# A change to a kernel

A Trainium2 kernel in Tile for eight cores. Each change is traced through the code before it is run; then its result is given, and at the end why.

## The inputs

From the reference program:

~~~python
kernel_name = 'mk_decoder_postln_d1_seqx_r4_360cb6'
~~~

The reference program's inputs, by name, type and shape, before any split over the cores:

~~~text
x: bfloat16 [16, 256, 512]
ctx_2048: bfloat16 [16, 256, 512]
mask_Bx1x2048_fk1: bfloat16 [16, 1, 512]
L0_attn_W_in_states: bfloat16 [1024, 512]
L0_attn_W_in_gates: bfloat16 [1024, 512]
L0_attn_conv_w: bfloat16 [1024, 4]
L0_attn_conv_b: bfloat16 [1024]
L0_attn_W_dt: bfloat16 [128, 1024]
L0_attn_W_b: bfloat16 [16, 1024]
L0_attn_W_c: bfloat16 [16, 1024]
L0_attn_W_dtproj: bfloat16 [1024, 128]
L0_attn_b_dtproj: bfloat16 [1024]
L0_attn_A_log: bfloat16 [1024, 16]
L0_attn_D: bfloat16 [1024]
L0_attn_W_out: bfloat16 [512, 1024]
L0_xattn_Wq: bfloat16 [256, 256]
L0_xattn_bq: bfloat16 [256]
L0_xattn_Wk: bfloat16 [256, 256]
L0_xattn_bk: bfloat16 [256]
L0_xattn_Wv: bfloat16 [256, 256]
L0_xattn_bv: bfloat16 [256]
L0_ffn_w_gate_up: bfloat16 [4096, 512]
L0_ffn_w_down: bfloat16 [512, 2048]
~~~

## The kernel

This version passes the check below.

~~~python
import contextlib
import numpy as np
import concourse.bass as bass
import concourse.tile as tile
from concourse import mybir
AF = mybir.ActivationFunctionType
ALU = mybir.AluOpType
AX = mybir.AxisListType
BF = mybir.dt.bfloat16
F16 = mybir.dt.float16
F32 = mybir.dt.float32
F32R = mybir.dt.float32r
GROUP = [list(range(8))]
ALL = ("core_a", "core_b", "hbm")
def input_shard_spec():
    return {
        "x": (ALL, None, None),
        "ctx_2048": (ALL, None, None),
        "mask_Bx1x2048_fk1": (ALL, None, None),
        "L0_attn_W_in_gates": (ALL, None),
        "L0_attn_W_out": (None, ALL),
        "L0_ffn_w_gate_up": (ALL, None),
        "L0_ffn_w_down": (None, ALL),
    }
def kernel(tc, ins, outs):
    nc = tc.nc
    V, S, G, T = nc.vector, nc.scalar, nc.gpsimd, nc.tensor
    out = outs[0]
    es = contextlib.ExitStack()
    with es:
        cst = es.enter_context(tc.sbuf_pool(name="cst", bufs=1))
        act = es.enter_context(tc.sbuf_pool(name="act", bufs=1))
        wrk = es.enter_context(tc.sbuf_pool(name="wrk", bufs=2))
        base = es
        psB = base.enter_context(tc.psum_pool(name="psB", bufs=2))
        psY = base.enter_context(tc.psum_pool(name="psY", bufs=1))
        late = contextlib.ExitStack()
        psG = late.enter_context(tc.psum_pool(name="psG", bufs=5))
        def gen():
            return psG.tile([128, 512], F32, name="g", tag="g")
        def genb():
            return psG.tile([128, 1024], BF, name="gb", tag="g")
        def behind(ins, prev):
            tc.add_manual_dep(ins.ins, prev.ins.name, mybir.DependencyInfo(mybir.DependencyClass.NoSync, mybir.DependencyReason.DATA),
                              reason="order")
        rows = cst.tile([64, 128], BF, name="rows")
        V.memset(rows[:], 0.0)
        zero = wrk.tile([128, 512], BF, name="zero", tag="u")
        V.memset(zero[:], 0.0)
        xt = [act.tile([128, 2, 512], BF, name=f"x{b}", tag=f"x{b}") for b in range(2)]
        nc.sync.dma_start(out=xt[0][:], in_=ins["x"][0].rearrange("(j p) f -> p j f", p=128))
        winn = act.tile([128, 8, 512], BF, name="winn", tag="dB1")
        for h in range(2):
            nc.scalar.dma_start(
                out=winn[:, 4 * h:4 * h + 4, :],
                in_=ins["L0_attn_W_in_states"][512 * h:512 * h + 512, :].rearrange("(j p) f -> p j f", p=128))
        convw = cst.tile([128, 8, 4], BF, name="convw")
        nc.sync.dma_start(out=convw[:], in_=ins["L0_attn_conv_w"].rearrange("(j p) k -> p j k", p=128))
        def rowload(r0, n, ap):
            nc.sync.dma_start(out=rows[r0:r0 + n, :], in_=ap)
        rowload(0, 8, ins["L0_attn_conv_b"].rearrange("(r c) -> r c", c=128))
        rowload(8, 8, ins["L0_attn_b_dtproj"].rearrange("(r c) -> r c", c=128))
        rowload(16, 8, ins["L0_attn_D"].rearrange("(r c) -> r c", c=128))
        rowload(24, 2, ins["L0_xattn_bq"].rearrange("(r c) -> r c", c=128))
        rowload(26, 2, ins["L0_xattn_bk"].rearrange("(r c) -> r c", c=128))
        rowload(32, 8, ins["mask_Bx1x2048_fk1"].rearrange("b o (r c) -> (b o r) c", c=128))
        wdtn = act.tile([128, 1024], BF, name="wdtn", tag="wdtn")
        nc.sync.dma_start(out=wdtn[:], in_=ins["L0_attn_W_dt"][:, :])
        wbcn = act.tile([32, 1024], BF, name="wbcn", tag="wbcn")
        nc.sync.dma_start(out=wbcn[0:16, :], in_=ins["L0_attn_W_b"][:, :])
        nc.sync.dma_start(out=wbcn[16:32, :], in_=ins["L0_attn_W_c"][:, :])
        wdpn = act.tile([128, 8, 128], BF, name="wdpn", tag="wdpn")
        nc.sync.dma_start(out=wdpn[:], in_=ins["L0_attn_W_dtproj"].rearrange("(j p) r -> p j r", p=128))
        alog = cst.tile([128, 8, 16], BF, name="alog")
        nc.sync.dma_start(out=alog[:], in_=ins["L0_attn_A_log"].rearrange("(j p) n -> p j n", p=128))
        gatn = act.tile([128, 512], BF, name="gatn", tag="gatn")
        nc.gpsimd.dma_start(out=gatn[:], in_=ins["L0_attn_W_in_gates"][:, :])
        outn = act.tile([128, 4, 128], BF, name="outn")
        nc.gpsimd.dma_start(out=outn[:], in_=ins["L0_attn_W_out"].rearrange("(j p) d -> p j d", p=128))
        gupn = act.tile([128, 4, 512], BF, name="gupn", tag="dt1")
        nc.gpsimd.dma_start(out=gupn[:], in_=ins["L0_ffn_w_gate_up"].rearrange("(j p) c -> p j c", p=128))
        dwnn = act.tile([128, 4, 256], BF, name="dwnn", tag="uT1")
        nc.gpsimd.dma_start(out=dwnn[:], in_=ins["L0_ffn_w_down"].rearrange("(j p) f -> p j f", p=128))
        qkvn = act.tile([128, 3, 2, 256], BF, name="qkvn", tag="z")
        for i, nm in enumerate(("Wq", "Wk", "Wv")):
            nc.gpsimd.dma_start(out=qkvn[:, i], in_=ins["L0_xattn_" + nm].rearrange("(j p) c -> p j c", p=128))
        bvr = cst.tile([1, 256], BF, name="bvr")
        nc.gpsimd.dma_start(out=bvr[:], in_=ins["L0_xattn_bv"].rearrange("(o c) -> o c", o=1))
        ctxt = [act.tile([128, 2, 512], BF, name=f"ctx{b}", tag=f"ctx{b}") for b in range(2)]
        for b in range(2):
            nc.sync.dma_start(out=ctxt[b][:], in_=ins["ctx_2048"][b].rearrange("(j p) f -> p j f", p=128))
        nc.sync.dma_start(out=xt[1][:], in_=ins["x"][1].rearrange("(j p) f -> p j f", p=128))
        ident = cst.tile([128, 128], BF, name="ident")
        G.memset(ident[:], 0.0)
        G.affine_select(out=ident[:], in_=ident[:], compare_op=ALU.not_equal, fill=1.0, base=0, pattern=[[-1, 128]], channel_multiplier=1)
        identh = cst.tile([128, 128], F16, name="identh")
        V.tensor_copy(identh[:], ident[:])
        mhalf = cst.tile([128, 1], F32, name="mhalf")
        V.memset(mhalf[:], -0.5)
        oneb = cst.tile([1, 128], BF, name="oneb")
        V.memset(oneb[:], 1.0)
        par = cst.tile([128, 2], F32, name="par")
        V.tensor_reduce(par[:, 0:1], ident[:].rearrange("p (a two s) -> p two a s", two=2, s=16)[:, 0], AX.XY, ALU.add)
        V.tensor_reduce(par[:, 1:2], ident[:].rearrange("p (a two s) -> p two a s", two=2, s=16)[:, 1], AX.XY, ALU.add)
        warm = gen()
        for _ in range(8):
            T.matmul(warm[:], zero[:, 0:128], zero[:], start=True, stop=True)
        spare = cst.tile([1, 2], F32, name="spare")
        S.activation(spare[:, 0:1], zero[0:1, 0:1], AF.Silu)
        eng = [0]
        def evict(o, i):
            eng[0] += 1
            if eng[0] % 2:
                V.tensor_copy(o, i)
            else:
                S.copy(o, i)
        def xT_of(b, ev):
            xT = wrk.tile([128, 4, 256], BF, name="xT", tag="xT")
            p = genb()
            for k in range(4):
                for j in range(2):
                    T.transpose(p[:, k * 256 + j * 128:k * 256 + j * 128 + 128], xt[b][:, j, k * 128:(k + 1) * 128], ident[:])
            ev(xT[:].rearrange("p k l -> p (k l)"), p[:])
            return xT
        xT0 = xT_of(0, evict)
        winT = act.tile([128, 4, 8, 128], BF, name="winT", tag="winT")
        cwf = cst.tile([128, 8, 4], F32, name="cwf")
        V.tensor_copy(cwf[:], convw[:])
        diagW = act.tile([128, 8, 4, 128], F32R, name="diagW", tag="diagW")
        for h in range(2):
            for k2 in range(2):
                p = genb()
                for kk in range(2):
                    for dt in range(4):
                        T.transpose(p[:, kk * 512 + dt * 128:kk * 512 + dt * 128 + 128],
                                    winn[:, 4 * h + dt, (2 * k2 + kk) * 128:(2 * k2 + kk + 1) * 128], ident[:])
                evict(winT[:, 2 * k2:2 * k2 + 2, 4 * h:4 * h + 4, :].rearrange("p k a b -> p k (a b)"), p[:].rearrange("p (k x) -> p k x", k=2))
        rpb = psG.tile([128, 64], BF, name="rpb", tag="g")
        T.transpose(rpb[:], rows[:], ident[:64, :64])
        cols = cst.tile([128, 64], F32, name="cols")
        V.tensor_copy(cols[:], rpb[:])
        for dt in range(8):
            for k in range(4):
                (V if dt < 5 else G).tensor_scalar(diagW[:, dt, k, :], ident[:], cwf[:, dt, k:k + 1], None, ALU.mult)
        wdtT = act.tile([128, 8, 128], F32R, name="wdtT", tag="wdtT")
        wbcT = cst.tile([128, 8, 32], F32R, name="wbcT")
        wdpT = act.tile([128, 8, 128], F32R, name="wdpT", tag="wdpT")
        negA = cst.tile([128, 8, 16], F32, name="negA")
        diagD = cst.tile([128, 8, 128], BF, name="diagD")
        bkm = cst.tile([128, 2, 2], F32, name="bkm")
        def small_weights():
            p = genb()
            for dt in range(8):
                T.transpose(p[:, dt * 128:dt * 128 + 128], wdtn[:, dt * 128:dt * 128 + 128], ident[:])
            evict(wdtT[:].rearrange("p a b -> p (a b)"), p[:])
            p = genb()
            for dt in range(8):
                T.transpose(p[:, dt * 32:dt * 32 + 32], wbcn[:, dt * 128:dt * 128 + 128], ident[:32, :32])
            evict(wbcT[:].rearrange("p a b -> p (a b)"), p[:, 0:256])
            p = genb()
            for dt in range(8):
                T.transpose(p[:, dt * 128:dt * 128 + 128], wdpn[:, dt, :], ident[:])
            evict(wdpT[:].rearrange("p a b -> p (a b)"), p[:])
        NA = 4
        abuf = [cst.tile([128, 2, 256], F32, name=f"abuf{i}") for i in range(NA)]
        for a in abuf:
            G.memset(a[:, :, 0:1], 0.0)
        acnt = [0]
        cbd = [nc.dram_tensor(f"c_rows{b}", [16, 256], BF) for b in range(2)]
        F, GS = {}, {}
        def front(b, xT, ev, between=None):
            hs = act.tile([128, 8, 256], BF, name=f"hs{b}", tag=f"hs{b}")
            hsf = act.tile([128, 8, 256], F32R, name=f"hsf{b}", tag="hf", bufs=2)
            hps = {}
            def proj(d2):
                hp = wrk.tile([128, 2, 259], F32R, name="hp", tag="hp", bufs=3)
                V.memset(hp[:, :, 0:3].bitcast(F32), 0.0)
                p = gen()
                for h in range(2):
                    for k in range(4):
                        T.matmul(p[:, h * 256:h * 256 + 256], winT[:, k, 2 * d2 + h, :], xT[:, k, :], start=k == 0, stop=k == 3)
                ev(hp[:, :, 3:259], p[:].rearrange("p (a l) -> p a l", a=2))
                hps[d2] = hp
            def conv(d2):
                hp = hps[d2]
                p = gen()
                for h in range(2):
                    for k in range(4):
                        T.matmul(p[:, h * 256:h * 256 + 256], diagW[:, 2 * d2 + h, k, :], hp[:, h, k:k + 256], start=k == 0, stop=k == 3)
                hps[d2] = p
            def silu(d2):
                p = hps[d2]
                for h in range(2):
                    dt = 2 * d2 + h
                    S.activation(hsf[:, dt, :], p[:, h * 256:h * 256 + 256], AF.Silu, bias=cols[:, dt:dt + 1])
            def contract(d2):
                for k in (2 * d2, 2 * d2 + 1):
                    T.matmul(pts[:, 0:256], wdtT[:, k, :], hsf[:, k, :], start=k == 0, stop=k == 7)
                    T.matmul(pbc[0:32, 0:256], wbcT[:, k, :], hsf[:, k, :], start=k == 0, stop=k == 7)
            def narrow(d2):
                G.tensor_copy(hs[:, 2 * d2:2 * d2 + 2, :], hsf[:, 2 * d2:2 * d2 + 2, :].bitcast(F32))
            proj(0)
            yield
            for d2 in range(4):
                if d2 < 3:
                    proj(d2 + 1)
                if d2 == 1 and between:
                    between()
                conv(d2)
                if b == 0:
                    silu(d2)
                    narrow(d2)
                    if d2 == 1:
                        pts, pbc = [psB.tile([128, 512], F32, name=nm, tag="dbu") for nm in ("pts", "pbc")]
                        contract(0)
                    if d2:
                        contract(d2)
                yield
            if b:
                for d2 in range(4):
                    silu(d2)
                for _ in gates(b, xT):
                    pass
                yield
                pts, pbc = gen(), gen()
                for d2 in range(4):
                    narrow(d2)
                    contract(d2)
                    yield
            p = pts
            tsb = wrk.tile([128, 256], F32R, name="tsb", tag="tsb", bufs=1)
            ev(tsb[:], p[:, 0:256])
            BC = wrk.tile([32, 256], BF, name="BC", tag="BC", bufs=1)
            ev(BC[:], pbc[0:32, 0:256])
            nc.sync.dma_start(out=cbd[b][:, :], in_=BC[16:32, :])
            Cb = act.tile([128, 16, 256], BF, name=f"Cb{b}", tag=f"Cb{b}")
            nc.sync.dma_start(out=Cb[:].rearrange("p n l -> p (n l)"),
                              in_=cbd[b][:, :].rearrange("n l -> (n l)").unsqueeze(0).to_broadcast([128, 4096]))
            pt = genb()
            for j in range(2):
                T.transpose(pt[:, j * 16:j * 16 + 16], BC[0:16, j * 128:j * 128 + 128], ident[0:16, 0:16])
            BT = wrk.tile([128, 2, 16], BF, name="BT", tag="BT", bufs=1)
            ev(BT[:].rearrange("p a b -> p (a b)"), pt[:, 0:32])
            yield
            dtf = act.tile([128, 8, 256], BF, name=f"dt{b}", tag=f"dt{b}")
            zp = []
            for d2 in range(4):
                p = gen()
                for h in range(2):
                    T.matmul(p[:, h * 256:h * 256 + 256], wdpT[:, 2 * d2 + h, :], tsb[:], start=True, stop=True)
                zp.append(p)
            for d2 in range(4):
                for h in range(2):
                    dt = 2 * d2 + h
                    sp = S.activation(dtf[:, dt, :], zp[d2][:, h * 256:h * 256 + 256], AF.Softplus, bias=cols[:, 8 + dt:9 + dt])
            if b == 0:
                behind(S.activation(negA[:], alog[:], AF.Exp), sp)
                V.tensor_scalar(negA[:], negA[:], -1.0, None, ALU.mult)
            yield
            dB = act.tile([128, 2, 16, 128], BF, name=f"dB{b}", tag=f"dB{b}")
            uT = act.tile([128, 2, 8, 128], BF, name=f"uT{b}", tag=f"uT{b}")
            for q in range(4):
                for j in range(2):
                    (G if b or q > 1 else V).tensor_tensor(dB[:, j, 4 * q:4 * q + 4], ident[:].unsqueeze(1).to_broadcast([128, 4, 128]),
                                    BT[:, j, 4 * q:4 * q + 4].unsqueeze(2).to_broadcast([128, 4, 128]), ALU.mult)
                u = wrk.tile([128, 2, 256], BF, name="u", tag="u")
                V.tensor_tensor(u[:], dtf[:, 2 * q:2 * q + 2, :], hs[:, 2 * q:2 * q + 2, :], ALU.mult)
                p = genb()
                for j in range(2):
                    for h in range(2):
                        T.transpose(p[:, j * 256 + h * 128:j * 256 + h * 128 + 128], u[:, h, j * 128:j * 128 + 128], ident[:])
                ev(uT[:, :, 2 * q:2 * q + 2, :].rearrange("p j a d -> p j (a d)"), p[:, 0:512].rearrange("p (j x) -> p j x", j=2))
                yield
            F[b] = [hs, dtf, dB, Cb, uT]
        def gates(b, xT):
            gs = act.tile([128, 8, 256], BF, name=f"gs{b}", tag=f"gs{b}")
            GS[b] = gs
            for d2 in range(4):
                p = gen()
                for h in range(2):
                    for k in range(4):
                        T.matmul(p[:, h * 256:h * 256 + 256], gatT[:, 2 * d2 + h, k, :], xT[:, k, :], start=k == 0, stop=k == 3)
                o = gs[:, 2 * d2:2 * d2 + 2, :].rearrange("p a l -> p (a l)")
                if b:
                    S.activation(o, p[:], AF.Silu)
                else:
                    th = wrk.tile([128, 512], BF, name="th", tag="u")
                    S.activation(th[:], p[:], AF.Tanh, scale=0.5)
                    V.scalar_tensor_tensor(o, th[:], 1.0, p[:], ALU.add, ALU.mult)
                yield
        gat_all = cst.tile([128, 8, 1024], BF, name="gat_all")
        gatT = gat_all[:, :, 0:512].rearrange("p r (k d) -> p r k d", k=4)
        outT = gat_all[:, :, 512:1024]
        ffn_d = nc.dram_tensor("ffn_gathered", [8, 128, 3072], BF)
        FW = {}
        def load_ffn_weights():
            gup, dwn = [], []
            for r, tag in enumerate(("dt0", "hs0", "uT0", "gs0")):
                t = act.tile([128, 4, 512], BF, name=f"gup{r}", tag=tag)
                nc.sync.dma_start(out=t[:].rearrange("p a b -> p (a b)"), in_=ffn_d[r, :, 0:2048])
                gup.append(t[:])
            for r, tag in ((4, "dB0"), (6, "Cb0")):
                t = act.tile([128, 2, 4, 512], BF, name=f"gup{r}", tag=tag)
                nc.sync.dma_start(out=t[:].rearrange("p r a b -> p r (a b)"), in_=ffn_d[r:r + 2, :, 0:2048].rearrange("r p f -> p r f"))
                gup += [t[:, 0], t[:, 1]]
            t = act.tile([128, 8, 2, 512], BF, name="dwn", tag="diagW")
            nc.sync.dma_start(out=t[:].rearrange("p r a b -> p r (a b)"), in_=ffn_d[:, :, 2048:3072].rearrange("r p f -> p r f"))
            FW["gup"], FW["dwn"] = gup, [t[:, i] for i in range(8)]
        def gather(dst, src, pattern="R p f -> S p R f"):
            with tc.collective(replica_groups=GROUP, shared_outs=[dst], sems=1) as cc:
                (recv,) = cc.sems
                cc.remote_dma_broadcast_einops(dst, src, remote_sem=recv, repeat=pattern)
                cc.wait_inc(recv, 16, acquire=[dst])
        def prep1():
            mine = act.tile([128, 1024], BF, name="mine1", tag="gs1")
            p = genb()
            for k in range(4):
                T.transpose(p[:, k * 128:k * 128 + 128], gatn[:, k * 128:k * 128 + 128], ident[:])
            for j in range(4):
                T.transpose(p[:, 512 + j * 128:640 + j * 128], outn[:, j, :], ident[:])
            evict(mine[:], p[:])
            gather(gat_all[:], mine[:])
        wsc = cst.tile([128, 2], F32, name="wsc")
        sums = cst.tile([128, 2], F32, name="sums")
        ssum = cst.tile([128, 8, 2], F32, name="ssum")
        wT = []
        def prep2a():
            junk = act.tile([128, 2048], BF, name="junk", tag="hs1")
            S.activation(junk[:], gupn[:].rearrange("p a b -> p (a b)"), AF.Abs, accum_out=sums[:, 0:1])
            S.activation(junk[:, 0:1024], dwnn[:].rearrange("p a b -> p (a b)"), AF.Abs, accum_out=sums[:, 1:2])
            gather(ssum[:], sums[:])
        def prep2b():
            w = act.tile([128, 3072], BF, name="wT", tag="Cb1")
            for k in range(2):
                p = genb()
                for kk in range(2):
                    for j in range(4):
                        T.transpose(p[:, kk * 512 + j * 128:kk * 512 + j * 128 + 128], gupn[:, j, (2 * k + kk) * 128:(2 * k + kk + 1) * 128], ident[:])
                evict(w[:, k * 1024:k * 1024 + 1024], p[:])
            p = genb()
            for i in range(2):
                for j in range(4):
                    T.transpose(p[:, i * 512 + j * 128:i * 512 + j * 128 + 128], dwnn[:, j, i * 128:i * 128 + 128], ident[:])
            evict(w[:, 2048:3072], p[:])
            s2 = cst.tile([128, 2], F32, name="s2")
            V.tensor_reduce(s2[:], ssum[:].rearrange("p r c -> p c r"), AX.X, ALU.add)
            p = gen()
            ones = act.tile([128, 128], F32, name="ones", tag="gatn")
            V.memset(ones[:], 1.0)
            T.matmul(p[:, 0:2], ones[:], s2[:], start=True, stop=True)
            V.tensor_scalar(wsc[:, 0:1], p[:, 0:1], 1.0 / (4096 * 512), 1e-5, ALU.mult, ALU.max)
            V.tensor_scalar(wsc[:, 1:2], p[:, 1:2], 1.0 / (2048 * 512), 1e-5, ALU.mult, ALU.max)
            lim = cst.tile([128, 6], F32, name="lim")
            V.tensor_scalar(lim[:, 0:2], wsc[:], -1.0, None, ALU.mult)
            V.reciprocal(lim[:, 2:4], lim[:, 0:2])
            t16 = act.tile([128, 3072], F16, name="t16w", tag="hf", bufs=2)
            mine = act.tile([128, 3072], BF, name="mine2", tag="hf", bufs=2)
            for (a, e, c) in ((0, 2048, 0), (2048, 3072, 1)):
                V.tensor_scalar(w[:, a:e], w[:, a:e], wsc[:, c:c + 1], lim[:, c:c + 1], ALU.min, ALU.max)
                V.tensor_scalar(t16[:, a:e], w[:, a:e], lim[:, 2 + c:3 + c], 1536.0, ALU.mult, ALU.add)
                V.tensor_scalar(mine[:, a:e], t16[:, a:e], 1536.0, None, ALU.subtract)
            gather(ffn_d[:, :, :], mine[:], "R p f -> S R p f")
        Z = {}
        def mamba(b):
            hs, dtf, dB, Cb, uT = F[b]
            z = act.tile([128, 8, 256], BF, name=f"z{b}", tag="z")
            Z[b] = z
            pend = []
            ytile, last = [None], [None]
            def reduce_n(dt, q, hc):
                first = None
                if q == 0:
                    ytile[0] = psY.tile([128, 512], F32, name="y", tag="y")[:, 0:256]
                    first = T.matmul(ytile[0], diagD[:, dt, :], hs[:, dt, :], start=True, stop=False)
                for i in range(4):
                    m = T.matmul(ytile[0], ident[:], hc[:, i, :], start=False, stop=(q == 3 and i == 3))
                    first = first or m
                behind(first, last[0])
            def gate(dt):
                V.scalar_tensor_tensor(z[:, dt, :], ytile[0], 1.0 if b else 0.5, GS[b][:, dt, :], ALU.mult, ALU.mult)
            for dt in range(8):
                for q in range(4):
                    h = wrk.tile([128, 4, 256], BF, name="h", tag="h", bufs=3)
                    for i in range(2):
                        a = abuf[acnt[0] % NA]
                        acnt[0] += 1
                        n = 4 * q + 2 * i
                        for e in range(2):
                            S.activation(a[:, e, 1:256], dtf[:, dt, 1:256], AF.Exp, scale=negA[:, dt, n + e:n + e + 1])
                        p = psB.tile([128, 512], F32, name="dbu", tag="dbu").rearrange("p (a l) -> p a l", a=2)
                        for j in (0, 0, 1, 1):
                            last[0] = T.matmul(p[:, :, j * 128:j * 128 + 128], uT[:, j, dt, :], dB[:, j, n:n + 2, :], start=True, stop=True)
                        V.tensor_tensor_scan(h[:, 2 * i:2 * i + 2, :].rearrange("p a l -> p (a l)"), a[:].rearrange("p a l -> p (a l)"),
                                             p[:].rearrange("p a l -> p (a l)"), 0.0, ALU.mult, ALU.add)
                        if i == 0 and len(pend) > 1:
                            reduce_n(*pend.pop(0))
                        if i == 1 and q == 1 and dt:
                            gate(dt - 1)
                            if b and dt == 7:
                                out_proj(b, range(7))
                        yield
                    hc = wrk.tile([128, 4, 256], BF, name="hc", tag="hc", bufs=3)
                    G.tensor_tensor(hc[:], h[:], Cb[:, 4 * q:4 * q + 4, :], ALU.mult)
                    pend.append((dt, q, hc))
            while pend:
                reduce_n(*pend.pop(0))
                yield
            gate(7)
        def ln_stats(src):
            st = wrk.tile([128, 6], F32, name="st", tag="st", bufs=2)
            mv = wrk.tile([128, 2], F32, name="mv", tag="mv", bufs=2)
            r = wrk.tile([128, 3], F32, name="rs", tag="rs", bufs=4)
            V.bn_stats(st[:], src)
            V.bn_aggr(mv[:], st[:])
            V.tensor_scalar(r[:, 0:1], mv[:, 1:2], 1e-5, None, ALU.add)
            G.tensor_tensor(r[:, 1:2], r[:, 0:1], mhalf[:], ALU.pow)
            V.scalar_tensor_tensor(r[:, 2:3], mv[:, 0:1], -1.0, r[:, 1:2], ALU.mult, ALU.mult)
            return r
        KV = {}
        bq4 = cst.tile([128, 1], F32, name="bq4")
        qkvT = cst.tile([128, 3, 2, 256], BF, name="qkvT")
        def prep_qkv():
            for i in range(3):
                p = genb()
                for k in range(2):
                    for j in range(2):
                        T.transpose(p[:, k * 256 + j * 128:k * 256 + j * 128 + 128], qkvn[:, i, j, k * 128:k * 128 + 128], ident[:])
                evict(qkvT[:, i].rearrange("p k o -> p (k o)"), p[:, 0:512])
            V.tensor_scalar(bq4[:], cols[:, 25:26], 0.25, None, ALU.mult)
            for ot in range(2):
                V.tensor_scalar(bkm[:, ot, :], par[:], cols[:, 26 + ot:27 + ot], None, ALU.mult)
        def kv(b):
            kz = act.tile([128, 2, 2, 512], BF, name=f"kz{b}")
            va = act.tile([128, 4, 16, 17], BF, name=f"va{b}")
            for ot in range(2):
                p = gen()
                for k in range(2):
                    T.matmul(p[:], qkvT[:, 1, k, ot * 128:ot * 128 + 128], ctxt[b][:, k, :], start=k == 0, stop=k == 1)
                V.tensor_scalar(kz[:, ot, 0, :], p[:], cols[:, 26 + ot:27 + ot], par[:, 0:1], ALU.add, ALU.mult)
                S.activation(kz[:, ot, 1, :], p[:], AF.Identity, bias=bkm[:, ot, 1:2], scale=par[:, 1:2])
                yield
            for st in range(4):
                p = gen()
                for k in range(2):
                    T.matmul(p[:, 0:256], ctxt[b][:, k, st * 128:st * 128 + 128], qkvT[:, 2, k, :], start=k == 0, stop=False)
                T.matmul(p[:, 0:256], oneb[:], bvr[:], start=False, stop=True)
                m = cols[:, 32 + b * 4 + st:33 + b * 4 + st]
                S.activation(va[:, st, :, 0:16], p[:, 0:256].rearrange("p (h d) -> p h d", h=16), AF.Copy, scale=m)
                V.tensor_copy(va[:, st, :, 16:17], m.unsqueeze(1).to_broadcast([128, 16, 1]))
                yield
            KV[b] = (kz, va)
        X2 = {}
        PS = {}
        def pair():
            return PS["s"].tile([128, 2, 512], F32, name="s2b", tag="s2b")
        def bank(shape=(128, 512), dt=F32):
            return psB.tile(list(shape), dt, name="bk", tag="dbu")
        PRE = {}
        def out_proj(b, dts):
            if b not in PRE:
                PRE[b] = pair()
                for j in range(2):
                    T.matmul(PRE[b][:, j, :], ident[:], xt[b][:, j, :], start=True, stop=False)
            for j in range(2):
                for dt in dts:
                    T.matmul(PRE[b][:, j, :], Z[b][:, dt, j * 128:j * 128 + 128], outT[:, dt, :], start=False, stop=dt == 7)
        def attn(b):
            z = Z[b]
            x1 = act.tile([128, 2, 512], BF, name="x1", tag="wdtn")
            out_proj(b, range(8) if b == 0 else [7])
            pp = PRE[b]
            for j in range(2):
                p = pp[:, j, :]
                r = ln_stats(p)
                S.activation(x1[:, j, :], p, AF.Identity, bias=r[:, 2:3], scale=r[:, 1:2])
                yield
            qt = act.tile([128, 2, 512], BF, name="qt", tag="wbcn")
            pp = pair()
            for ot in range(2):
                for k in range(2):
                    T.matmul(pp[:, ot, :], qkvT[:, 0, k, ot * 128:ot * 128 + 128], x1[:, k, :], start=k == 0, stop=k == 1)
            V.tensor_scalar(qt[:, 0, :], pp[:, 0, :], cols[:, 24:25], 0.25, ALU.add, ALU.mult)
            if b:
                S.activation(qt[:, 1, :], pp[:, 1, :], AF.Identity, bias=bq4[:], scale=0.25)
            else:
                V.tensor_scalar(qt[:, 1, :], pp[:, 1, :], cols[:, 25:26], 0.25, ALU.add, ALU.mult)
            yield
            kz, va = KV[b]
            at = act.tile([128, 4, 256], BF, name="at", tag="wdpn")
            sc = {}
            def scores(step):
                g, st = step // 4, step % 4
                ot, hp, pr = g // 4, (g // 2) % 2, g % 2
                p = pair()
                for e in range(2):
                    base = 32 * (2 * hp + e)
                    T.matmul(p[:, e, :], kz[base:base + 32, ot, pr, st * 128:st * 128 + 128], qt[base:base + 32, ot, :],
                             start=True, stop=True, tile_position=(base, 0))
                sc[step] = p
            po = [None]
            pts = {}
            def weigh(step):
                g, st = step // 4, step % 4
                ot, hp, pr = g // 4, (g // 2) % 2, g % 2
                if g % 2 == 0 and st == 0:
                    po[0] = PS["o"].tile([128, 512], F32, name="po", tag="po")
                pov = po[0][:, 0:272].rearrange("p (h t d) -> p h t d", h=4, t=4)
                pt = pts.pop(step)
                for e in range(2):
                    hd = ot * 8 + hp * 4 + pr + 2 * e
                    for tt in range(4):
                        T.matmul(pov[:, pr + 2 * e, tt, :], pt[:, e, tt * 128:tt * 128 + 128], va[:, st, hd, :],
                                 start=st == 0 and pr == 0 and e == 0 and tt == 0, stop=st == 3, skip_group_check=True)
                if pr == 1 and st == 3:
                    rc = wrk.tile([128, 4, 4, 1], F32, name="rc", tag="rc")
                    V.tensor_scalar(rc[:], pov[:, :, :, 16:17], 1e-30, None, ALU.max)
                    V.reciprocal(rc[:], rc[:])
                    tm = cols[:, 32 + b * 4:36 + b * 4].unsqueeze(1).unsqueeze(3).to_broadcast([128, 4, 4, 1])
                    V.tensor_tensor(rc[:], rc[:], tm, ALU.mult)
                    hg = ot * 2 + hp
                    V.tensor_tensor(at[:, :, hg * 64:hg * 64 + 64].rearrange("p t (h d) -> p h t d", h=4), pov[:, :, :, 0:16],
                                    rc[:].to_broadcast([128, 4, 4, 16]), ALU.mult)
            scores(0)
            yield
            for step in range(32):
                p = sc.pop(step)
                pt = pts[step] = wrk.tile([128, 2, 512], BF, name="pt", tag="hp", bufs=3)
                S.activation(pt[:].rearrange("p e t -> p (e t)"), p[:].rearrange("p e t -> p (e t)"), AF.Exp)
                if step + 1 < 32:
                    scores(step + 1)
                if step:
                    weigh(step - 1)
                yield
            weigh(31)
            yield
            x2f = act.tile([128, 2, 512], F32, name="x2f", tag="wdtT" if b == 0 else "uT1")
            pp = pair()
            for ot in range(2):
                p = pp[:, ot, :]
                T.matmul(p, ident[:], x1[:, ot, :], start=True, stop=False)
                for tt in range(4):
                    T.matmul(p[:, tt * 128:tt * 128 + 128], at[:, tt, ot * 128:ot * 128 + 128], ident[:], start=False, stop=tt == 3)
            for ot in range(2):
                p = pp[:, ot, :]
                r = ln_stats(p)
                S.activation(x2f[:, ot, :], p, AF.Identity, bias=r[:, 2:3], scale=r[:, 1:2])
                yield
            X2[b] = x2f
        def quant_scale(mx, w):
            qs = wrk.tile([128, 5], F32, name="qs", tag="qs", bufs=4)
            V.tensor_scalar(qs[:, 0:1], mx, 1e-5, 1.0 / 127.0, ALU.max, ALU.mult)
            V.reciprocal(qs[:, 1:2], qs[:, 0:1])
            V.scalar_tensor_tensor(qs[:, 4:5], qs[:, 0:1], -1.0, wsc[:, w:w + 1], ALU.mult, ALU.mult)
            if w == 0:
                V.tensor_scalar(qs[:, 2:3], qs[:, 4:5], 0.5, None, ALU.mult)
                V.tensor_tensor(qs[:, 3:4], qs[:, 2:3], qs[:, 4:5], ALU.mult)
            return qs
        mine_o = [None, None]
        def ffn(b):
            x2f = X2[b]
            mine_o[b] = act.tile([128, 2, 512], BF, name=f"mo{b}", tag=f"x{b}")
            st = [{}, {}]
            def quant_x(j):
                d = st[j]
                mx = wrk.tile([128, 1], F32, name="mx", tag="mx")
                V.tensor_reduce(mx[:], x2f[:, j, :], AX.X, ALU.max, apply_absolute_value=True)
                qs = d["qs"] = quant_scale(mx[:], 0)
                t16 = wrk.tile([128, 512], F16, name="t16", tag="u")
                V.tensor_scalar(t16[:], x2f[:, j, :], qs[:, 1:2], 1536.0, ALU.mult, ALU.add)
                d["t16"] = t16
            def turn_x(j):
                d = st[j]
                pT = bank((128, 1024), F16)
                for k in range(4):
                    T.transpose(pT[:, k * 128:k * 128 + 128], d["t16"][:, k * 128:k * 128 + 128], identh[:])
                d["xqT"] = wrk.tile([128, 4, 128], BF, name="xqT", tag="xqT")
                V.tensor_scalar(d["xqT"][:].rearrange("p a b -> p (a b)"), pT[:, 0:512], 1536.0, None, ALU.subtract)
                d["hf"] = act.tile([128, 2048], F32, name="hf", tag="hf", bufs=2)
                d["mx4"] = wrk.tile([128, 5], F32, name="mx4", tag="mx4")
            def up(j, fb):
                d = st[j]
                qs, hf = d["qs"], d["hf"]
                if PS["mode"] == "s":
                    p = pair()
                    pp = [p[:, 0, :], p[:, 1, :]]
                else:
                    pp = [bank()[:], bank()[:]]
                for e in range(2):
                    for k in range(4):
                        T.matmul(pp[e], d["xqT"][:, k, :], FW["gup"][fb + 4 * e][:, k, :], start=k == 0, stop=k == 3)
                ts_ = act.tile([128, 2, 512], F32, name="ts_", tag="wdpT")
                th, sa = ts_[:, 0, :], ts_[:, 1, :]
                ho = hf[:, fb * 512:fb * 512 + 512]
                if b:
                    S.activation(sa, pp[0], AF.Silu, scale=qs[:, 4:5])
                    V.scalar_tensor_tensor(ho, pp[1], qs[:, 4:5], sa, ALU.mult, ALU.mult)
                else:
                    S.activation(th, pp[0], AF.Tanh, scale=qs[:, 2:3])
                    V.scalar_tensor_tensor(sa, th, 1.0, pp[0], ALU.add, ALU.mult)
                    V.scalar_tensor_tensor(ho, pp[1], qs[:, 3:4], sa, ALU.mult, ALU.mult)
                V.tensor_reduce(d["mx4"][:, fb:fb + 1], hf[:, fb * 512:fb * 512 + 512], AX.X, ALU.max, apply_absolute_value=True)
            def quant_h(j):
                d = st[j]
                V.tensor_reduce(d["mx4"][:, 4:5], d["mx4"][:, 0:4], AX.X, ALU.max)
                q2 = d["q2"] = quant_scale(d["mx4"][:, 4:5], 1)
                d["hw"] = hw = act.tile([128, 2, 1024], F16, name="hw", tag="winT")
                S.activation(hw[:, 0, :], d["hf"][:, 0:1024], AF.Copy, scale=q2[:, 1:2], bias=1536.0)
                V.tensor_scalar(hw[:, 1, :], d["hf"][:, 1024:2048], q2[:, 1:2], 1536.0, ALU.mult, ALU.add)
            def turn_h(j):
                d = st[j]
                d["hqT"] = []
                for g in range(2):
                    pT = bank((128, 1024), F16)
                    for i in range(8):
                        T.transpose(pT[:, i * 128:i * 128 + 128], d["hw"][:, g, i * 128:i * 128 + 128], identh[:])
                    hqT = wrk.tile([128, 8, 128], BF, name="hqT", tag="xT")
                    d["hqT"].append(hqT)
                    o = hqT[:].rearrange("p a b -> p (a b)")
                    if g:
                        V.tensor_scalar(o, pT[:], 1536.0, None, ALU.subtract)
                    else:
                        S.activation(o, pT[:], AF.Copy, bias=-1536.0)
            def down(j):
                d = st[j]
                p = psY.tile([128, 512], F32, name="pd", tag="y") if PS["mode"] == "b" else PS["o"].tile([128, 512], F32, name="pd", tag="po")
                for f in range(16):
                    T.matmul(p[:], d["hqT"][f // 8][:, f % 8, :], FW["dwn"][f // 2][:, f % 2, :], start=f == 0, stop=f == 15)
                d["p"] = p
            def norm(j):
                d = st[j]
                x3 = wrk.tile([128, 512], F32, name="x3", tag="x3", bufs=1)
                V.scalar_tensor_tensor(x3[:], d["p"][:], d["q2"][:, 4:5], x2f[:, j, :], ALU.mult, ALU.add)
                r = ln_stats(x3[:])
                S.activation(mine_o[b][:, j, :], x3[:], AF.Identity, bias=r[:, 2:3], scale=r[:, 1:2])
            quant_x(0)
            yield
            quant_x(1)
            turn_x(0)
            yield
            turn_x(1)
            yield
            for fb in range(4):
                up(0, fb)
                yield
            quant_h(0)
            up(1, 0)
            yield
            up(1, 1)
            yield
            turn_h(0)
            yield
            up(1, 2)
            yield
            up(1, 3)
            yield
            down(0)
            quant_h(1)
            yield
            norm(0)
            yield
            turn_h(1)
            yield
            down(1)
            yield
            norm(1)
            yield
        def store(b, j):
            ev = act.tile([128, 8, 512], BF, name="ev", tag=("dB1", "Cb1")[j])
            gather(ev[:], mine_o[b][:, j, :])
            dst = out.rearrange("(r b) (j p) f -> b j p r f", b=2, p=128)[b, j]
            nc.sync.dma_start(out=dst, in_=ev[:])
        def drain(g):
            for _ in g:
                pass
        def merge(main, other, ratio, finish=True):
            credit = 0.0
            for _ in main:
                credit += ratio
                while credit >= 1:
                    next(other, None)
                    credit -= 1
            if finish:
                drain(other)
        def scalar_copy(o, i):
            S.copy(o, i)
        def early():
            small_weights()
            for dt in range(8):
                V.tensor_scalar(diagD[:, dt, :], ident[:], cols[:, 16 + dt:17 + dt], None, ALU.mult)
            prep1()
            prep2a()
        drain(front(0, xT0, evict, early))
        def others0():
            yield from gates(0, xT0)
            prep2b()
            prep_qkv()
            yield
            yield from kv(0)
            xT1 = xT_of(1, scalar_copy)
            yield from front(1, xT1, scalar_copy)
            yield from kv(1)
        merge(mamba(0), others0(), 0.6)
        late.close()
        PS["s"] = es.enter_context(tc.psum_pool(name="psS", bufs=2, reuse_waits="tile"))
        PS["o"] = es.enter_context(tc.psum_pool(name="psO", bufs=1, reuse_waits="tile"))
        PS["mode"] = "s"
        def others1():
            load_ffn_weights()
            yield from attn(0)
            yield from ffn(0)
        rest = others1()
        merge(mamba(1), rest, 0.7, False)
        PS["mode"] = "b"
        merge(attn(1), rest, 0.4)
        store(0, 0)
        store(0, 1)
        PS["mode"] = "s"
        drain(ffn(1))
        store(1, 0)
        store(1, 1)
~~~

## The check

Each version is built for the chip and then run in the instruction-level simulator with its race detector on. The run must end, and the outputs must be finite and agree with the reference within bounds. A version can fail by a data race, a semaphore race, a deadlock, NaN or inf, wrong values, a read of memory that it has not written, or a refusal by the build. The simulator fills memory that was never written with NaN and refuses most reads of bytes that still belong to an earlier tile. Tile gives a tile its slot at its first write; tiles of one tag take their slots in the order in which the code first writes them, while other ready work may be reordered; a deadlock over slots is found when the kernel is built.

## Change 1, to the kernel above

~~~diff
--- before.py
+++ after.py
@@ -40,9 +40,15 @@
             return psG.tile([128, 512], F32, name="g", tag="g")
         def genb():
             return psG.tile([128, 1024], BF, name="gb", tag="g")
+        def after(ins, prev):
+            tc.add_manual_dep(ins.ins, prev.ins.name, mybir.DependencyInfo(mybir.DependencyClass.Sync, mybir.DependencyReason.DATA),
+                              reason="group")
         def behind(ins, prev):
             tc.add_manual_dep(ins.ins, prev.ins.name, mybir.DependencyInfo(mybir.DependencyClass.NoSync, mybir.DependencyReason.DATA),
                               reason="order")
+        ident = cst.tile([128, 128], BF, name="ident")
+        G.memset(ident[:], 0.0)
+        G.affine_select(out=ident[:], in_=ident[:], compare_op=ALU.not_equal, fill=1.0, base=0, pattern=[[-1, 128]], channel_multiplier=1)
         rows = cst.tile([64, 128], BF, name="rows")
         V.memset(rows[:], 0.0)
         zero = wrk.tile([128, 512], BF, name="zero", tag="u")
@@ -90,9 +96,6 @@
         for b in range(2):
             nc.sync.dma_start(out=ctxt[b][:], in_=ins["ctx_2048"][b].rearrange("(j p) f -> p j f", p=128))
         nc.sync.dma_start(out=xt[1][:], in_=ins["x"][1].rearrange("(j p) f -> p j f", p=128))
-        ident = cst.tile([128, 128], BF, name="ident")
-        G.memset(ident[:], 0.0)
-        G.affine_select(out=ident[:], in_=ident[:], compare_op=ALU.not_equal, fill=1.0, base=0, pattern=[[-1, 128]], channel_multiplier=1)
         identh = cst.tile([128, 128], F16, name="identh")
         V.tensor_copy(identh[:], ident[:])
         mhalf = cst.tile([128, 1], F32, name="mhalf")
@@ -171,7 +174,7 @@
         def front(b, xT, ev, between=None):
             hs = act.tile([128, 8, 256], BF, name=f"hs{b}", tag=f"hs{b}")
             hsf = act.tile([128, 8, 256], F32R, name=f"hsf{b}", tag="hf", bufs=2)
-            hps = {}
+            hps, tail = {}, [None]
             def proj(d2):
                 hp = wrk.tile([128, 2, 259], F32R, name="hp", tag="hp", bufs=3)
                 V.memset(hp[:, :, 0:3].bitcast(F32), 0.0)
@@ -186,13 +189,15 @@
                 p = gen()
                 for h in range(2):
                     for k in range(4):
-                        T.matmul(p[:, h * 256:h * 256 + 256], diagW[:, 2 * d2 + h, k, :], hp[:, h, k:k + 256], start=k == 0, stop=k == 3)
+                        tail[0] = T.matmul(p[:, h * 256:h * 256 + 256], diagW[:, 2 * d2 + h, k, :], hp[:, h, k:k + 256], start=k == 0, stop=k == 3)
                 hps[d2] = p
             def silu(d2):
                 p = hps[d2]
                 for h in range(2):
                     dt = 2 * d2 + h
-                    S.activation(hsf[:, dt, :], p[:, h * 256:h * 256 + 256], AF.Silu, bias=cols[:, dt:dt + 1])
+                    i = S.activation(hsf[:, dt, :], p[:, h * 256:h * 256 + 256], AF.Silu, bias=cols[:, dt:dt + 1])
+                    if b and dt == 0:
+                        after(i, tail[0])
             def contract(d2):
                 for k in (2 * d2, 2 * d2 + 1):
                     T.matmul(pts[:, 0:256], wdtT[:, k, :], hsf[:, k, :], start=k == 0, stop=k == 7)
@@ -217,10 +222,9 @@
                         contract(d2)
                 yield
             if b:
-                for d2 in range(4):
-                    silu(d2)
-                for _ in gates(b, xT):
-                    pass
+                with tc.high_priority():
+                    for d2 in range(4):
+                        silu(d2)
                 yield
                 pts, pbc = gen(), gen()
                 for d2 in range(4):
@@ -247,12 +251,13 @@
             for d2 in range(4):
                 p = gen()
                 for h in range(2):
-                    T.matmul(p[:, h * 256:h * 256 + 256], wdpT[:, 2 * d2 + h, :], tsb[:], start=True, stop=True)
+                    m = T.matmul(p[:, h * 256:h * 256 + 256], wdpT[:, 2 * d2 + h, :], tsb[:], start=True, stop=True)
                 zp.append(p)
-            for d2 in range(4):
-                for h in range(2):
-                    dt = 2 * d2 + h
-                    sp = S.activation(dtf[:, dt, :], zp[d2][:, h * 256:h * 256 + 256], AF.Softplus, bias=cols[:, 8 + dt:9 + dt])
+            with tc.high_priority():
+                for dt in range(8):
+                    sp = S.activation(dtf[:, dt, :], zp[dt // 2][:, dt % 2 * 256:dt % 2 * 256 + 256], AF.Softplus, bias=cols[:, 8 + dt:9 + dt])
+                    if b and dt == 0:
+                        after(sp, m)
             if b == 0:
                 behind(S.activation(negA[:], alog[:], AF.Exp), sp)
                 V.tensor_scalar(negA[:], negA[:], -1.0, None, ALU.mult)
@@ -261,7 +266,7 @@
             uT = act.tile([128, 2, 8, 128], BF, name=f"uT{b}", tag=f"uT{b}")
             for q in range(4):
                 for j in range(2):
-                    (G if b or q > 1 else V).tensor_tensor(dB[:, j, 4 * q:4 * q + 4], ident[:].unsqueeze(1).to_broadcast([128, 4, 128]),
+                    (G if (j if b else q > 1) else V).tensor_tensor(dB[:, j, 4 * q:4 * q + 4], ident[:].unsqueeze(1).to_broadcast([128, 4, 128]),
                                     BT[:, j, 4 * q:4 * q + 4].unsqueeze(2).to_broadcast([128, 4, 128]), ALU.mult)
                 u = wrk.tile([128, 2, 256], BF, name="u", tag="u")
                 V.tensor_tensor(u[:], dtf[:, 2 * q:2 * q + 2, :], hs[:, 2 * q:2 * q + 2, :], ALU.mult)
@@ -272,7 +277,7 @@
                 ev(uT[:, :, 2 * q:2 * q + 2, :].rearrange("p j a d -> p j (a d)"), p[:, 0:512].rearrange("p (j x) -> p j x", j=2))
                 yield
             F[b] = [hs, dtf, dB, Cb, uT]
-        def gates(b, xT):
+        def gates(b, xT, gen):
             gs = act.tile([128, 8, 256], BF, name=f"gs{b}", tag=f"gs{b}")
             GS[b] = gs
             for d2 in range(4):
@@ -281,12 +286,9 @@
                     for k in range(4):
                         T.matmul(p[:, h * 256:h * 256 + 256], gatT[:, 2 * d2 + h, k, :], xT[:, k, :], start=k == 0, stop=k == 3)
                 o = gs[:, 2 * d2:2 * d2 + 2, :].rearrange("p a l -> p (a l)")
-                if b:
-                    S.activation(o, p[:], AF.Silu)
-                else:
-                    th = wrk.tile([128, 512], BF, name="th", tag="u")
-                    S.activation(th[:], p[:], AF.Tanh, scale=0.5)
-                    V.scalar_tensor_tensor(o, th[:], 1.0, p[:], ALU.add, ALU.mult)
+                th = wrk.tile([128, 512], BF, name="th", tag="u")
+                S.activation(th[:], p[:], AF.Tanh, scale=0.5)
+                V.scalar_tensor_tensor(o, th[:], 1.0, p[:], ALU.add, ALU.mult)
                 yield
         gat_all = cst.tile([128, 8, 1024], BF, name="gat_all")
         gatT = gat_all[:, :, 0:512].rearrange("p r (k d) -> p r k d", k=4)
@@ -377,7 +379,7 @@
                     first = first or m
                 behind(first, last[0])
             def gate(dt):
-                V.scalar_tensor_tensor(z[:, dt, :], ytile[0], 1.0 if b else 0.5, GS[b][:, dt, :], ALU.mult, ALU.mult)
+                V.scalar_tensor_tensor(z[:, dt, :], ytile[0], 0.5, GS[b][:, dt, :], ALU.mult, ALU.mult)
             for dt in range(8):
                 for q in range(4):
                     h = wrk.tile([128, 4, 256], BF, name="h", tag="h", bufs=3)
@@ -416,6 +418,21 @@
             G.tensor_tensor(r[:, 1:2], r[:, 0:1], mhalf[:], ALU.pow)
             V.scalar_tensor_tensor(r[:, 2:3], mv[:, 0:1], -1.0, r[:, 1:2], ALU.mult, ALU.mult)
             return r
+        def ln_pair(p, o, split):
+            st = wrk.tile([128, 2, 6], F32, name="st2", tag="st2", bufs=1)
+            mv = wrk.tile([128, 2, 2], F32, name="mv2", tag="mv2", bufs=1)
+            r = wrk.tile([128, 3, 2], F32, name="rs2", tag="rs2", bufs=1)
+            for j in range(2):
+                V.bn_stats(st[:, j, :], p[:, j, :])
+                V.bn_aggr(mv[:, j, :], st[:, j, :])
+            V.tensor_scalar(r[:, 0, :], mv[:, :, 1], 1e-5, None, ALU.add)
+            G.tensor_tensor(r[:, 1, :], r[:, 0, :], mhalf[:].to_broadcast([128, 2]), ALU.pow)
+            V.scalar_tensor_tensor(r[:, 2, :], mv[:, :, 0], -1.0, r[:, 1, :], ALU.mult, ALU.mult)
+            S.activation(o[:, 0, :], p[:, 0, :], AF.Identity, bias=r[:, 2, 0:1], scale=r[:, 1, 0:1])
+            if split:
+                V.tensor_scalar(o[:, 1, :], p[:, 1, :], r[:, 1, 1:2], r[:, 2, 1:2], ALU.mult, ALU.add)
+            else:
+                S.activation(o[:, 1, :], p[:, 1, :], AF.Identity, bias=r[:, 2, 1:2], scale=r[:, 1, 1:2])
         KV = {}
         bq4 = cst.tile([128, 1], F32, name="bq4")
         qkvT = cst.tile([128, 3, 2, 256], BF, name="qkvT")
@@ -429,7 +446,7 @@
             V.tensor_scalar(bq4[:], cols[:, 25:26], 0.25, None, ALU.mult)
             for ot in range(2):
                 V.tensor_scalar(bkm[:, ot, :], par[:], cols[:, 26 + ot:27 + ot], None, ALU.mult)
-        def kv(b):
+        def kv(b, gen):
             kz = act.tile([128, 2, 2, 512], BF, name=f"kz{b}")
             va = act.tile([128, 4, 16, 17], BF, name=f"va{b}")
             for ot in range(2):
@@ -453,6 +470,8 @@
         PS = {}
         def pair():
             return PS["s"].tile([128, 2, 512], F32, name="s2b", tag="s2b")
+        def half():
+            return pair()[:, 0, :]
         def bank(shape=(128, 512), dt=F32):
             return psB.tile(list(shape), dt, name="bk", tag="dbu")
         PRE = {}
@@ -469,11 +488,8 @@
             x1 = act.tile([128, 2, 512], BF, name="x1", tag="wdtn")
             out_proj(b, range(8) if b == 0 else [7])
             pp = PRE[b]
-            for j in range(2):
-                p = pp[:, j, :]
-                r = ln_stats(p)
-                S.activation(x1[:, j, :], p, AF.Identity, bias=r[:, 2:3], scale=r[:, 1:2])
-                yield
+            ln_pair(pp, x1, b)
+            yield
             qt = act.tile([128, 2, 512], BF, name="qt", tag="wbcn")
             pp = pair()
             for ot in range(2):
@@ -539,12 +555,15 @@
                 p = pp[:, ot, :]
                 T.matmul(p, ident[:], x1[:, ot, :], start=True, stop=False)
                 for tt in range(4):
-                    T.matmul(p[:, tt * 128:tt * 128 + 128], at[:, tt, ot * 128:ot * 128 + 128], ident[:], start=False, stop=tt == 3)
-            for ot in range(2):
-                p = pp[:, ot, :]
-                r = ln_stats(p)
-                S.activation(x2f[:, ot, :], p, AF.Identity, bias=r[:, 2:3], scale=r[:, 1:2])
-                yield
+                    m = T.matmul(p[:, tt * 128:tt * 128 + 128], at[:, tt, ot * 128:ot * 128 + 128], ident[:], start=False, stop=tt == 3)
+            ln_pair(pp, x2f, b)
+            if b:
+                w = bank()
+                for i in range(12):
+                    k = T.matmul(w[:], ident[:], x1[:, 0, :], start=True, stop=True)
+                    if i == 0:
+                        behind(k, m)
+            yield
             X2[b] = x2f
         def quant_scale(mx, w):
             qs = wrk.tile([128, 5], F32, name="qs", tag="qs", bufs=4)
@@ -664,17 +683,23 @@
             yield
             norm(1)
             yield
-        def store(b, j):
-            ev = act.tile([128, 8, 512], BF, name="ev", tag=("dB1", "Cb1")[j])
-            gather(ev[:], mine_o[b][:, j, :])
-            dst = out.rearrange("(r b) (j p) f -> b j p r f", b=2, p=128)[b, j]
-            nc.sync.dma_start(out=dst, in_=ev[:])
+        def store(b, j, n=1):
+            f = 512 // n
+            ev = act.tile([128, n, 8, f], BF, name="ev", tag=("dB1", "Cb1")[j])
+            dst = out.rearrange("(r b) (j p) (n f) -> b j n p r f", b=2, p=128, n=n)[b, j]
+            for i in range(n):
+                gather(ev[:, i], mine_o[b][:, j, i * f:i * f + f])
+            for i in range(n):
+                nc.sync.dma_start(out=dst[i], in_=ev[:, i])
         def drain(g):
             for _ in g:
                 pass
-        def merge(main, other, ratio, finish=True):
+        def merge(main, other, ratio, finish=True, urgent=False):
             credit = 0.0
-            for _ in main:
+            while True:
+                with tc.high_priority() if urgent else contextlib.nullcontext():
+                    if next(main, 0) == 0:
+                        break
                 credit += ratio
                 while credit >= 1:
                     next(other, None)
@@ -690,15 +715,16 @@
             prep1()
             prep2a()
         drain(front(0, xT0, evict, early))
+        XT = []
         def others0():
-            yield from gates(0, xT0)
+            yield from gates(0, xT0, gen)
             prep2b()
             prep_qkv()
             yield
-            yield from kv(0)
+            yield from kv(0, gen)
             xT1 = xT_of(1, scalar_copy)
             yield from front(1, xT1, scalar_copy)
-            yield from kv(1)
+            XT.append(xT1)
         merge(mamba(0), others0(), 0.6)
         late.close()
         PS["s"] = es.enter_context(tc.psum_pool(name="psS", bufs=2, reuse_waits="tile"))
@@ -706,15 +732,17 @@
         PS["mode"] = "s"
         def others1():
             load_ffn_weights()
+            yield from gates(1, XT[0], half)
+            yield from kv(1, half)
             yield from attn(0)
             yield from ffn(0)
         rest = others1()
-        merge(mamba(1), rest, 0.7, False)
+        merge(mamba(1), rest, 0.85, False)
         PS["mode"] = "b"
-        merge(attn(1), rest, 0.4)
+        merge(attn(1), rest, 0.4, urgent=True)
         store(0, 0)
         store(0, 1)
         PS["mode"] = "s"
         drain(ffn(1))
         store(1, 0)
-        store(1, 1)
+        store(1, 1, 2)
~~~

### Trace

1. The hunks in order.
 - `after` is added (a Sync edge), and `ident` is built earlier.
 - `conv` stores its last matmul in `tail`. `silu` for b=1 ties dt 0 to it.
 - The b=1 `silu` loop becomes high priority, and `gates` leaves `front`.
 - The Softplus loop is flattened, made high priority and tied to the last `wdpT` matmul.
 - The `dB` products for b=1 are split between V and G.
 - `gates` takes its allocator as a parameter and always uses the Tanh form. `gate` uses 0.5.
 - `ln_pair` (tags st2, mv2, rs2, one buffer each) replaces `ln_stats` in `attn`.
 - `kv` takes an allocator, and `half` is new.
 - Twelve extra matmuls go into `w = bank()` for b=1.
 - `store` takes a split `n`, and `merge` takes `urgent`.
 - `gates(1)` and `kv(1)` move into `others1`, the ratio becomes 0.85, and `store(1, 1, 2)` splits the last gather.

2. `ident` moves up. Its two writers are still G memset and G affine_select, and every reader follows them. `hps, tail = {}, [None]` is set before `conv` runs. This hunk only reorders writers ahead of readers.

3. Can `after(i, tail[0])` starve psG, which has five slots? The b=1 tiles are written in the order P0, P1, C0, P2, C1, P3, C2, C3. Each P is freed by the scalar copy into `hp`. At C3, C0 to C2 are held and P3 is evicted, so C3 gets a slot. The first silu then waits for C3's last matmul, which waits for no silu. `pts` can take the fifth slot and `pbc` one that a silu has freed. The edge points backward and C3 gets its slot without any silu, so there is no cycle.

4. Softplus: `zp` needs four of the five slots. `pts`, `pbc` and `pt` are freed by the `ev` copies to `tsb`, `BC` and `BT`. The matmuls read `tsb`. The first Softplus waits for `m`, the last of the eight, whose slot comes from those copies. High priority cannot put the Softplus before its own ancestors. The indices are right: dt=0 reads zp[0][0:256], dt=3 zp[1][256:512], dt=7 zp[3][256:512].

5. Who writes `GS[1]` before `gate(0)` of mamba(1) reads it? That gate is traced at dt=1, q=1, i=1, after 8+3=11 yields. By then `rest` has had floor(11·0.85)=9 advances. The first runs `load_ffn_weights` and gate pair 0, and the fourth runs pair 3. All eight rows of `gs1` are therefore traced by the fourth advance, before the first gate. `XT[0]` is appended at the end of `others0`, which merge drains. xT1 holds slot 1 of tag "xT" until these matmuls read it, and the hqT tiles come later. The writes precede the reads.

6. Values: th=tanh(p/2), o=(th+1)·p=2·silu(p), and `gate` multiplies by 0.5 for both b. The factor agrees.

7. `half` returns `pair()[:, 0, :]`, one bank of a two-bank tile. `gates` uses `p[:, h * 256:h * 256 + 256]`, width 512; `kv` uses `p[:]` and `p[:, 0:256]`. Only written columns are read, and the second bank is neither written nor read. PSUM holds psB 2 + psY 1 + psS 4 + psO 1 = 8 banks, as before. `kv(1)` gives two plus four tiles, each released by its ACT or V readers. `KV[1]` is set by the tenth or eleventh advance, long before attn(1).

8. Does PRE[1] plus the new pacing block psS? mamba yields 64+2=66 times, so `rest` gets 56 advances: 4 for gates, 6 for kv, 37 for attn(0) (1+1+1+32+1+1), then 9 for ffn(0). PRE[1] is allocated after 59 yields, at 50 advances, when attn(0) has ended. The later `up` calls, (0,0) to (0,3), (1,0) and (1,1), cycle through the other slot, each freed by its own readers. At mode "b" `up(1,2)` and `up(1,3)` take psB and `down` takes psY. Slots keep turning over.

9. `ln_pair` shapes: `mv[:, :, 1]` is [128,2], `r[:, 0, :]` is [128,2] and `mhalf` is broadcast to [128,2]. GpSimd touches only SBUF here, as the Trainium skill's PSUM page requires. The columns `r[:, 1, 1:2]` and `r[:, 2, 1:2]` are [128,1] fp32 scalars for j=1. With split, ACT reads bank 0 of the pair while V reads bank 1. The PSUM page makes a collision a matter of the same bank and quadrant, and these banks differ. The single-buffered tags are taken by attn(0) twice, then attn(1) twice, in code order, each released by its last reader in `ln_pair`.

10. Space is tight, so it is added per partition, with small tiles rounded up to 32 bytes.
 - act: 147712. It includes diagW 16384, hf 16384, Cb 16384, dB 16384, kz 8192 and va 4352.
 - cst: about 33824, with gat_all 16384 and abuf 8192.
 - wrk: about 31008, plus 64+32+32=128 new.
 - Sum: 212672. The SBUF page of the Trainium skill leaves about 208 KiB, or 212992.
 It fits with little over. `ev` keeps 8192 bytes at either n.

11. The extra matmuls: `w` is one psB bank, bf16 operands [128,128] and [128,512], each with start and stop. Nothing reads it, and `behind(k, m)` points to an earlier matmul on the same engine. ffn(0) ends after 17 yields, so its 8 remaining advances are used by attn(1) yield 20. Its banks therefore come before `w`. The slot frees when the matmuls finish.

12. `merge`: generators yield None, and `None == 0` is False; exhaustion returns 0 and breaks. With `urgent`, attn(1) is favoured, but its tags are ordered by code and it waits on no ffn(0) tile traced later than it.

13. `store(1, 1, 2)`: f=256, and `ev[:, i]` is [128,8,256], matching S p R f. `dst[i]` is [p,r,f] with columns n·256+f, matching the source `i * f:i * f + f`. The two gathers write disjoint halves of one tile, each with its own collective, semaphore and `acquire`; the DMAs read after the acquires. Does the second gather's arrival race with the first's DMA? The halves do not overlap.

14. V takes dB j=0 and G takes j=1 for b=1: disjoint slices, inputs starting at partition 0, all in SBUF.

15. No failing access was found. The riskiest new access is gate(0) reading `GS[1]` from the deferred gates. It is closed by `yield from gates(1, XT[0], half)`, traced within four advances. The remaining doubt is the SBUF margin and the two gathers into one tile. The forecast is a pass.

Verdict before the run: it passes the check (chance of passing: 77 in 100).

### Result

The version passed the check.

## Why change 1 passed

A near version deadlocked:

~~~text
concourse.bass_interp.DeadlockException: Deadlock detected!
Tile x1_3036 (needed by I-3049, InstActivation from kernel.py::431) is waiting for a slot of tag 'wdtn' of pool 'act' (bufs=1); all of that tag's slots are held by x1_1957.
If the tiles on a line above must be live at the same time, raise bufs= for their tag or give some of them another tag.
Core 0, ins I-3050, InstTensorScalarPtr from kernel.py::433 deadlocked waiting for instruction I-3049, InstActivation from kernel.py::431 to complete in instruction I-3050
Core 0, ins I-3053, InstMatmult from kernel.py::497 deadlocked waiting for instruction I-3049, InstActivation from kernel.py::431 to complete in instruction I-3053
[cut]
~~~

From that version to this one:

~~~diff
--- before.py
+++ after.py
@@ -738,5 +738,5 @@
             yield from ffn(0)
         rest = others1()
-        merge(mamba(1), rest, 0.7, False)
+        merge(mamba(1), rest, 0.85, False)
         PS["mode"] = "b"
         merge(attn(1), rest, 0.4, urgent=True)
~~~

The weak place is the hand-over from mamba(1) to attn(1). Both attn calls write `x1` with `tag="wdtn"`, one buffer, and attn(0) reads its `x1` last in `T.matmul(p, ident[:], x1[:, ot, :], start=True, stop=False)`, just before its final yield.

mamba(1) yields 64+2=66 times. `rest` needs 4 (gates) + 6 (kv) + 37 (attn(0)) = 47 advances to trace that read. At 0.7 it gets floor(46.2)=46, one short. attn(1)'s write of `x1` is then traced ahead of attn(0)'s last reads, and merge advances `rest` again only after attn(1)'s third yield. The message shows this: `x1_3036` waits for `wdtn`, held by `x1_1957`. The attn(0) read also takes a `pair()` traced after attn(1)'s pairs, whose `qt` matmuls need the new `x1`, which likely closes the cycle (I-3053 waits on I-3049).

At `merge(mamba(1), rest, 0.85, False)` it gets 56, nine to spare. Before the change attn(0) came first with 39 yields, so 0.7 sufficed. The rule: tiles of one tag are first written in code order, as the check's text says, and a slot is held until the last read or write of its tile.

On a chip. No chip run of this version is shown, and a pass in the simulator leaves that open.

The trace in hindsight. The forecast was right. Step 8 decided it: 66 yields, 56 advances, attn(0) through at 47; all recount correctly, though it asked only about psS slots and never named `wdtn`.

Step 15 names the wrong risk: "The riskiest new access is gate(0) reading `GS[1]`". Those gates need 4 advances and even 0.7 gives 7 by then; the place that gives way first as the ratio falls is attn(0)'s last `x1` read, which needs advance 47 where 0.7 gives 46 and 0.85 gives 56.

Step 12 asserted the ordering of attn(1)'s tags without testing `x1`. Step 10's 212672 bytes recounts, so the pass settles the doubt over space. It also clears, in the simulator only, the two gathers into one `ev`.

To carry over. When work is moved into a generator that is advanced by a ratio, recount its yields up to the last read of every single-buffer tag that the next phase rewrites, and compare with the advances that the ratio gives.
